# A change to a kernel

A Trainium2 kernel in raw Bass. Each change is traced through the code before it is run; then its result is given, and at the end why.

## The inputs

From the reference program:

~~~python
kernel_name = 'mk_gnn_preln_d4_gnn_r32_5c0426'
~~~

The reference program's inputs, by name, type and shape:

~~~text
x: float32 [3125, 128]
src: int32 [100000]
dst: int32 [100000]
L0_gnn_W: float32 [128, 128]
L0_gnn_b: float32 [128]
L1_gnn_Ws: float32 [3, 128, 128]
L1_gnn_Wd: float32 [3, 128, 128]
L1_gnn_att_s: float32 [3, 4, 32]
L1_gnn_att_d: float32 [3, 4, 32]
L1_gnn_b: float32 [3, 128]
L2_gnn_M_w: float32 [128, 256]
L2_gnn_M_b: float32 [128]
L2_gnn_U_w: float32 [128, 1664]
L2_gnn_U_b: float32 [128]
L2_gnn_bn_gamma: float32 [128]
L2_gnn_bn_beta: float32 [128]
L3_gnn_W1_neigh: float32 [128, 128]
L3_gnn_W1_root: float32 [128, 128]
L3_gnn_b1: float32 [128]
L3_gnn_W2_neigh: float32 [128, 128]
L3_gnn_W2_root: float32 [128, 128]
L3_gnn_b2: float32 [128]
~~~

## The kernel

This version passes the check below. Parts that the changes do not touch are left out, as marked.

~~~python
from contextlib import ExitStack
import concourse.bass as bass
from concourse import mybir
ALU = mybir.AluOpType
ACT = mybir.ActivationFunctionType
F32 = mybir.dt.float32
BF16 = mybir.dt.bfloat16
F16 = mybir.dt.float16
I32 = mybir.dt.int32
P = 128
D = 128
H = 4
C = D // H
HC = C + 1
GATW = H * HC
BIG = 1.5e38
NEG_SLOPE, GAT_EPS = 0.2, 1e-16
LN_EPS, BN_EPS, STD_EPS, PNA_DELTA = 1e-5, 1e-5, 1e-30, 2.5
MEAN0, GAT, PNA, MEAN1, MEAN2 = "mean0", "gat", "pna", "mean1", "mean2"
KINDS = [MEAN0, GAT, GAT, GAT, PNA, MEAN1, MEAN2]
# ... lines 21 to 26 stand in the diff
        self.number, self.kind = number, kind
        self.steps = 7 if kind == PNA else 14
        self.by_pe = 2 if kind in (MEAN0, MEAN1, MEAN2) else 0
# ... lines 30 to 32 left out
        self.table_w = H * HC + 2 * H if kind == GAT else D
        self.step_w = {PNA: 3 * D, GAT: self.table_w}.get(kind, D)
        self.gather_at = D if kind == PNA else 0
        self.state_w = {PNA: 4 * D, GAT: GATW + H}.get(kind, D)
# ... lines 37 to 46 left out
        self.small0 = b.small0 + (12 * b.groups if b.kind == GAT else 0) if b else 0
        self.exps0 = b.exps0 + (b.groups if b.kind == GAT else 0) if b else 0
# ... lines 49 to 53 left out
def build(nc, x, src, dst, W0, b0, Ws, Wd, att_s, att_d, gat_b, M_w, M_b, U_w, U_b, gamma, beta,
          W1n, W1r, b1, W2n, W2r, b2, out):
    N, E = x.shape[0], src.shape[0]
# ... lines 57 to 62 stand in the diff
    LAST_LANE = E - (P - 1) * LANE
    HI = NN // P
    assert N == NP * NT and NP <= P and 0 < LAST_LANE <= LANE and LANE % (14 * SLOTS) == 0
    passes = []
    for n, kind in enumerate(KINDS):
        passes.append(Pass(n, kind, LANE, passes[-1] if passes else None))
    GMAX = max(SLOTS * p.steps * p.step_w for p in passes)
    RMAX = max(ROWS_SLOTS * p.steps * p.state_w for p in passes)
    TW = max(p.table_w for p in passes)
    with ExitStack() as ctx:
        def sb(name, shape, dt=F32):
# ... lines 74 to 76 left out
        def sem(name):
            return ctx.enter_context(nc.semaphore(name))
        table_d = {w: nc.dram_tensor(f"table{w}", (NN, w), F32).ap() for w in {p.table_w for p in passes}}
# ... lines 80 to 85 left out
        xt = sb("xt", [P, NT, D])
        hT = sb("hT", [P, NT, P])
        root = sb("root", [P, NT, D])
# ... lines 89 to 100 left out
        ones = sb("ones", [P, P])
        before = sb("before", [P, P])
# ... lines 103 to 108 left out
        tmp = sb("tmp", [P, 4, NT])
        start = sb("start_s", [P, NT])
        last = sb("last_s", [P, NT])
        has = sb("has", [P, NT])
        nohas = sb("nohas", [P, NT])
        hrec = sb("hrec", [P, NT])
        cbias = sb("cbias", [P, NT])
# ... lines 116 to 119 left out
        stats = sb("stats", [P, NT, 6])
        mv = sb("mv", [P, NT, 2])
        rstd = sb("rstd", [P, NT])
        wT = sb("wT", [P, 16, D])
        w_att = sb("w_att", [P, 3, GATW + H])
        w_sage = sb("w_sage", [P, 2, 2 * D])
        rowb = sb("rowb", [P, 10, D])
        B0, BG, BM, BU, BGAM, BBET, B1, B2 = 0, 1, 4, 5, 6, 7, 8, 9
        eps = sb("eps", [P, 2])
# ... lines 129 to 137 left out
        sm = sb("sm", [P, 3, NT, 2 * H])
        rden = sb("rden", [P, NT, H])
        bn = sb("bn", [P, 3, D])
# ... lines 141 to 144 left out
        psY = [ps(f"psY{i}", [P, 512]) for i in range(2)]
# ... lines 146 to 148 left out
        psS = ps("psS", [P, 512])
# ... lines 150 to 166 left out
        def ytab(p):
            return ring[:, 0:NT * p.table_w].rearrange("p (t w) -> p t w", w=p.table_w)
# ... lines 169 to 172 left out
        aggT = ring[:, NT * 4 * D:NT * 4 * D + 8 * P].rearrange("p (a w) -> p a w", a=2)
        rest = ring[:, NT * (TW + D):NT * (2 * TW + D)].rearrange("p (t w) -> p t w", w=TW)
        assert NT * (2 * TW + D) <= GMAX and NT * 4 * D + 8 * P <= GMAX + RMAX
        def ends(p):
            return ring[:, 0:NT * p.state_w].rearrange("p (t w) -> p t w", w=p.state_w)
# ... lines 178 to 180 left out
        crossed = side[:, 0:NT * (GATW + H)].rearrange("p (t w) -> p t w", w=GATW + H)
        hbn = side[:, 0:NT * D].rearrange("p (t w) -> p t w", w=D)
# ... lines 183 to 193 left out
        var_rdy, std_rdy = sem("var_rdy"), sem("std_rdy")
        u_rdy = sem("u_rdy")
        hT_ps, hT_rdy = sem("hT_ps"), sem("hT_rdy")
        y_ps, y_rdy = sem("y_ps"), sem("y_rdy")
        table_out = sem("table_out")
# ... lines 199 to 221 left out
        laneT_ps = sem("laneT_ps")
        laneE_in, laneE_rdy = sem("laneE_in"), sem("laneE_rdy")
# ... lines 224 to 237 stand in the diff
                 (w_raw[:, 3:16, :], U_w.rearrange("o (k d) -> o k d", d=D)),
                 (w_att[:, :, 0:D], Ws.rearrange("l k n -> k l n")),
# ... lines 240 to 244 left out
                 (rowb[:, BG:BG + 3, :], gat_b.partition_broadcast(P))]
        loads += [(rowb[:, n, :], v.partition_broadcast(P))
                  for n, v in ((B0, b0), (BM, M_b), (BU, U_b), (BGAM, gamma), (BBET, beta), (B1, b1), (B2, b2))]
        block = ctx.enter_context(nc.Block())
        @block.sync
        def _(sp):
# ... lines 251 to 259 left out
            sp.dma_start(xt[0:NP, :, :], x.rearrange("(p t) d -> p t d", t=NT)).then_inc(x_in, 16)
# ... lines 261 to 264 left out
                         side[:, 0:LANE * H]).then_inc(zero_in, 16)
            sp.wait_ge(pe_src_rdy, 1)
# ... lines 267 to 274 stand in the diff
                lanes = rows_d[p.state_w].rearrange("(p j) w -> p j w", j=LANE)
                def broadcast(rnd, s):
# ... lines 277 to 295 left out
                if p.number == 0:
# ... lines 297 to 301 left out
                    sp.dma_start(start_d.rearrange("(p t) -> p t", t=NT), start[:]).then_inc(seg_out, 16)
                    sp.dma_start(last_d.rearrange("(p t) -> p t", t=NT), last[:]).then_inc(seg_out, 16)
# ... lines 304 to 314 stand in the diff
        def _(pool):
            pool.memset(ident[:], 0.0).then_inc(const_step, 1)
# ... lines 317 to 326 left out
            pool.iota(node_id[:], [[1, NT]], base=0, channel_multiplier=NT,
                      allow_small_or_imprecise_dtypes=True).then_inc(const_rdy, 1)
# ... lines 329 to 343 stand in the diff
                                            in_offset=bass.IndirectOffsetOnAxis(ap=dfirst_i[:, 0:1], axis=0)
# ... lines 345 to 369 left out
                pool.wait_ge(laneT_ps, p.number + 1)
# ... lines 371 to 377 stand in the diff
            act.wait_ge(src_in, 32)
            act.wait_ge(lanes_rdy, 1)
# ... lines 380 to 393 stand in the diff
                        act.wait_ge(y_rdy, 2 * NT * p.number + 10 * (b + 1))
                        nc.scalar.copy(table_s[:, 5 * b:5 * b + 5, 0, 0:w], ytab(p)[:, 5 * b:5 * b + 5, :]).then_inc(hi_rdy, 1)
# ... lines 396 to 398 left out
                def window(rnd, s):
                    at = bass.ds(rnd * (SLOTS * p.steps) + s * p.steps, p.steps)
                    z = s % SLOTS
                    nc.scalar.copy(src_win[:, z, 0:p.steps], src_i[:, at]).then_inc(src_rdy, 1)
                    nc.scalar.copy(keep_win[:, z, :, 0:p.steps], keep[:, :, at]).then_inc(keep_rdy, 1)
                def fetch(rnd, s, final=False):
# ... lines 405 to 411 left out
                    for k in range(p.by_pe):
                        ins = nc.scalar.copy(rows[:, p.by_dma + k, p.gather_at:p.gather_at + p.table_w],
                                             psY[k][:, 0:p.table_w])
                    ins.then_inc(fetched_rdy, 1)
                def group(rnd, s, final):
# ... lines 417 to 421 left out
                    if p.kind == GAT:
                        act.wait_ge(small, rnd * (12 * SLOTS) + (p.small0 + 12 * s + 9))
                        nc.scalar.activation(cw_b[:], d_b[:], ACT.Exp).then_inc(exp_rdy, 1)
                    elif p.kind == PNA:
                        rows = gathered_rows(p, s)
                        act.wait_ge(gathered[s], p.gathered(rnd))
                        nc.scalar.activation(rows[:, :, 0:D], rows[:, :, D:2 * D], ACT.Square).then_inc(sq_rdy, 1)
# ... lines 429 to 433 left out
                window(0, 0)
# ... lines 435 to 441 stand in the diff
                with act.Fori(1, p.rounds - 1, 1) as rnd:
# ... lines 443 to 446 left out
                if p.number == 0:
                    act.wait_ge(ln_in, 1)
                    nc.scalar.activation(amp[:], deg[:], ACT.Ln, bias=1.0).then_inc(ln_rdy, 1)
                if p.kind == GAT:
# ... lines 451 to 467 stand in the diff
        def _(pe):
            pe.wait_ge(const_rdy, 5)
            pe.wait_ge(w_in, 16 * len(loads))
            for b in range(4):
                if b >= 2:
                    pe.wait_ge(wT_rdy, b - 1)
                for k in range(4):
                    ins = nc.tensor.transpose(psT[b % 2][:, k * P:(k + 1) * P], w_raw[:, 4 * b + k, :], ident[:])
                ins.then_inc(wT_ps, 1)
# ... lines 477 to 479 left out
            nc.tensor.transpose(psS[0:2 * LANE // 14, 0:P], lane_x[:, 0, 0:2 * LANE // 14], ident[:]).then_inc(pe_src_ps, 1)
# ... lines 481 to 490 stand in the diff
                w = {MEAN0: wT[:, 0, :], GAT: w_att[:, g % 3, :], PNA: wT[:, 1:3, :].rearrange("p a d -> p (a d)"),
                     MEAN1: w_sage[:, 0, :], MEAN2: w_sage[:, 1, :]}[p.kind]
                for t in range(NT):
                    pe.wait_ge(hT_rdy, 7 * p.number + t // 4 + 1)
                    if t >= 2:
                        pe.wait_ge(y_rdy, 2 * NT * p.number + 2 * (t - 1))
                    nc.tensor.matmul(psY[t % 2][:, 0:w.shape[1]], hT[:, t, :], w, start=True, stop=True).then_inc(y_ps, 1)
                def fetch(rnd):
                    for s in range(SLOTS):
                        for k in range(p.by_pe):
# ... lines 501 to 503 left out
                            for t in range(NT):
                                if k == 0:
                                    pe.wait_ge(is_src_rdy, rnd * (NT * SLOTS) + (NT * (p.pe_groups0 + s) + t + 1))
                                for c in range(3):
                                    ins = nc.tensor.matmul(psY[k][:, 0:p.table_w], is_src[:, t, k * P:(k + 1) * P],
                                                           table_s[:, t, c, 0:p.table_w],
                                                           start=(t == 0 and c == 0), stop=(t == NT - 1 and c == 2))
                        ins.then_inc(fetched, 1)
                        if p.number == 0:
                            count(rnd, s)
                pe.wait_ge(y_rdy, 2 * NT * (p.number + 1))
                if p.by_pe:
                    pe.wait_ge(split_rdy, p.splits0 + 5)
                if p.number == 0:
                    pe.wait_ge(cleared, 5)
                    nc.tensor.matmul(psH[0:HI, 0:P], zeros_b[:, 0:HI], zeros_b[:], start=True, stop=False,
                                     skip_group_check=True)
                    def count(rnd, s):
                        pe.wait_ge(onehot_rdy, rnd * (2 * SLOTS) + 2 * (s + 1))
                        for k in range(p.steps):
                            ins = nc.tensor.matmul(psH[0:HI, 0:P], onehot[:, s % 2, k, P:P + HI],
                                                   onehot[:, s % 2, k, 0:P], start=False, stop=False,
                                                   skip_group_check=True)
                        ins.then_inc(counted, 1)
# ... lines 528 to 531 left out
                if p.number == 0:
                    nc.tensor.matmul(psH[0:HI, 0:P], zeros_b[:, 0:HI], zeros_b[:], start=False, stop=True,
                                     skip_group_check=True).then_inc(counted, 1)
                    pe.wait_ge(sums_rdy, 1)
                    nc.tensor.matmul(psS[:, 0:1], before[:], tmp[:, 0, NT - 1:NT], start=True, stop=True).then_inc(base_ps, 1)
                    pe.wait_ge(pick_rdy, 1)
                    for t in range(NT):
                        ins = nc.tensor.matmul(psS[:, 32 + t:33 + t], pick_t(t), ones[:, 0:1], start=True, stop=True)
                    ins.then_inc(cross_ps, 1)
# ... lines 541 to 545 left out
                for k in range(parts):
                    frm = lane_x[:, k, :] if p.kind == GAT else state_rows(p, 1)[:, p.steps - 1, k * D:(k + 1) * D]
                    ins = nc.tensor.transpose(psL[:, k * P:(k + 1) * P], frm, ident[:])
                ins.then_inc(laneT_ps, 1)
                pe.wait_ge(laneS_rdy, p.number + 1)
                for k in range(parts):
                    ins = nc.tensor.transpose(psZ[:, k * P:(k + 1) * P], lane_s[:, k, :], ident[:])
                ins.then_inc(laneZ_ps, 1)
                pe.wait_ge(Z_rdy, p.number + 1)
                for t in range(NT):
                    if t >= 2:
                        pe.wait_ge(node_rdy, NT * p.number + t - 1)
# ... lines 558 to 566 stand in the diff
                                ins = nc.tensor.transpose(psT[t % 2][:, k * P:(k + 1) * P],
                                                          ends(p)[:, t, k * D:(k + 1) * D], ident[:])
                            ins.then_inc(aggT_ps, 1)
                        if t >= 1:
                            v = t - 1
                            if v >= 2:
                                pe.wait_ge(pna_rdy, v - 1)
# ... lines 574 to 591 stand in the diff
        def _(dve):
            v = nc.vector
            chain = [0]
            def link(ins):
                chain[0] += 1
                ins.then_inc(dve_chain, 1)
                dve.wait_ge(dve_chain, chain[0])
# ... lines 599 to 607 stand in the diff
            v.memset(side[:], 0.0).then_inc(cleared, 1)
            v.memset(zeros_b[:], 0.0).then_inc(cleared, 1)
            v.memset(eps[:, 0:1], LN_EPS)
            v.memset(eps[:, 1:2], STD_EPS)
            link(v.memset(ones[:], 1.0))
# ... lines 613 to 623 left out
            v.tensor_copy(dlast[:, 0, :], dst_i[:, LANE - 1:LANE].broadcast_to([P, P])).then_inc(dl_rdy, 1)
            for b in range(4):
                dve.wait_ge(wT_ps, b + 1)
                v.tensor_copy(wT[:, 4 * b:4 * b + 4, :], psT[b % 2][:].rearrange("p (k d) -> p k d", d=D)).then_inc(wT_rdy, 1)
# ... lines 628 to 641 left out
            link(v.tensor_scalar(node_c[:], node_id[:], -float(MID), None, ALU.add))
            v.tensor_scalar(lane_x[:, 0, 0:2 * LANE // 14].rearrange("p (g m) -> p g m", m=2),
                            src_i[:].rearrange("p (g n) -> p g n", n=14)[:, :, 12:14], -float(MID), None,
                            ALU.add).then_inc(pe_cols, 1)
            dve.wait_ge(pe_src_ps, 1)
# ... lines 647 to 669 stand in the diff
                w = p.table_w
                def split(b):
                    if p.by_pe and 1 <= b <= 5:
                        at = slice(5 * b - 5, 5 * b)
                        dve.wait_ge(hi_rdy, p.splits0 + b)
                        dve.wait_ge(y_rdy, 2 * NT * p.number + 10 * b)
                        v.tensor_tensor(rest[:, at, 0:w], y[:, at, :], table_s[:, at, 0, 0:w], ALU.subtract).then_inc(rest_rdy, 1)
                    if p.by_pe and b >= 2:
                        at = slice(5 * b - 10, 5 * b - 5)
                        dve.wait_ge(mid_rdy, p.splits0 + b - 1)
                        v.tensor_tensor(table_s[:, at, 2, 0:w], rest[:, at, 0:w], table_s[:, at, 1, 0:w],
                                        ALU.subtract).then_inc(split_rdy, 1)
                for t in range(NT):
                    dve.wait_ge(y_ps, NT * p.number + t + 1)
                    pt = psY[t % 2]
                    if p.kind == GAT:
                        v.tensor_copy(y[:, t, 0:GATW].rearrange("p (h c) -> p h c", h=H)[:, :, 0:C],
                                      pt[:, 0:D].rearrange("p (h c) -> p h c", h=H)).then_inc(y_rdy, 1)
                        v.tensor_copy(y[:, t, GATW:GATW + 2 * H], pt[:, D:D + 2 * H]).then_inc(y_rdy, 1)
                    elif p.kind == MEAN0:
                        v.tensor_copy(y[:, t, :], pt[:, 0:D]).then_inc(y_rdy, 1)
                        v.tensor_copy(root[:, t, :], pt[:, 0:D]).then_inc(y_rdy, 1)
                    else:
                        bias = {PNA: BM, MEAN1: B1, MEAN2: B2}[p.kind]
                        v.tensor_copy(y[:, t, :], pt[:, 0:D]).then_inc(y_rdy, 1)
                        v.tensor_tensor(root[:, t, :], pt[:, D:2 * D], rowb[:, bias, :], ALU.add).then_inc(y_rdy, 1)
# ... lines 696 to 699 left out
                if p.kind == GAT:
                    dve.wait_ge(ad_in, 16 * (g + 1))
                    link(v.tensor_tensor(ad_lane, ad_lane, over_heads(fresh[:], H), ALU.mult))
                    dve.wait_ge(ad_first_in, 16 * (g + 1))
                    link(v.tensor_copy(ad_lane[:, 0, :], ad_first[:, GATW + H:GATW + 2 * H]))
                    for h in range(H):
# ... lines 706 to 715 stand in the diff
                    if type(rnd) is not int or rnd > 0 or s > 0:
# ... lines 717 to 723 left out
                def group(rnd, s, final=False):
# ... lines 725 to 728 left out
                    at = rnd * (SLOTS * p.steps * p.ops)
# ... lines 730 to 745 left out
                    if p.kind == GAT:
# ... lines 747 to 751 left out
                        v.tensor_tensor(e_b[:], rows[:, :, GATW:GATW + H], ad_lane[:, edges, :], ALU.add).then_inc(small, 1)
# ... lines 753 to 759 left out
                        v.tensor_tensor(d_b[:, 0, :, :], m_b[:, 0:14, :], over_heads(kw[:, 1, :], H), ALU.min).then_inc(small, 1)
                        after(7)
                        v.tensor_tensor(d_b[:, 0, :, :], d_b[:, 0, :, :], m_b[:, 1:15, :], ALU.subtract).then_inc(small, 1)
                        v.tensor_tensor(d_b[:, 1, :, :], e_b[:], m_b[:, 1:15, :], ALU.subtract).then_inc(small, 1)
                    if type(rnd) is not int or rnd > 0 or s >= ROWS_SLOTS:
                        dve.wait_ge(rows_out[r], rnd * (SLOTS // ROWS_SLOTS * 16) + (p.rows0 + s // ROWS_SLOTS * 16))
                    if p.kind == GAT:
                        v.tensor_copy(state[:, :, GATW:GATW + H], m_b[:, 1:15, :]).then_inc(small, 1)
# ... lines 768 to 802 left out
                if p.number == 0:
# ... lines 804 to 823 left out
                    v.tensor_copy(start_i[:], tmp[:, 1, :]).then_inc(index_rdy, 1)
# ... lines 825 to 839 left out
                if p.kind == GAT:
# ... lines 841 to 846 left out
                    num, den, mx = (psL[:, k * P:(k + 1) * P] for k in range(3))
# ... lines 848 to 851 left out
                    v.tensor_tensor(lane_e[:, 1, :], mx, lane_s[:, 2, :], ALU.subtract).then_inc(laneE_in, 1)
# ... lines 853 to 861 left out
                    link(v.tensor_copy(z[:, :, C:HC], heads[1][:, :, 0:1]))
                    v.tensor_copy(Z[:, GATW:GATW + H], heads[2][:, :, 0]).then_inc(Z_rdy, 1)
                else:
                    dve.wait_ge(laneT_ps, p.number + 1)
                    parts = 4 if p.kind == PNA else 1
                    for k in range(parts):
                        f, o0, o1 = (same[:, 0, :], ALU.mult, ALU.add) if k < 2 else (same[:, 1, :], ALU.min, ALU.max)
                        ins = v.tensor_tensor_scan(lane_s[:, k, :], f, psL[:, k * P:(k + 1) * P], 0.0, o0, o1)
                    ins.then_inc(laneS_rdy, 1)
# ... lines 871 to 940 stand in the diff
                        link(v.tensor_tensor(o, pt[:, 3 * D:4 * D], rowb[:, BU, :], ALU.add))
# ... lines 942 to 962 stand in the diff
def kernel(**inputs):
# ... lines 964 to 978 left out
~~~

## The check

Each version is built for the chip and then run in the instruction-level simulator with its race detector on. The run must end, and the outputs must be finite and agree with the reference within bounds. A version can fail by a data race, a semaphore race, a deadlock, NaN or inf, wrong values, a read of memory that it has not written, or a refusal by the build. The simulator fills memory that was never written with NaN and refuses most reads of bytes that still belong to an earlier tile.

## Change 1, to the kernel above

~~~diff
--- before.py
+++ after.py
@@ -21,6 +21,7 @@
 GAT_FIRST, PNA_PASS, OUT_PASS = 1, 4, 6
 NORMED = [0, 1, 4, 5]
 SLOTS = 4
+BT = 5
 ROWS_SLOTS = 2
 class Pass:
     def __init__(self, number, kind, lane, before):
@@ -57,6 +58,7 @@
     NT = 25
     NP = N // NT
     NN = P * NT
+    NB = NT // BT
     MID = N // 2
     LANE = 784
     EP = P * LANE
@@ -224,14 +226,15 @@
         laneS_rdy = sem("laneS_rdy")
         laneZ_ps, Z_rdy = sem("laneZ_ps"), sem("Z_rdy")
         node_ps, node_rdy = sem("node_ps"), sem("node_rdy")
-        ends_in = sem("ends_in")
+        ends_in = [sem(f"ends_in{b}") for b in range(NB)]
         ga_in, ga_rdy = sem("ga_in"), sem("ga_rdy")
         ln_in, ln_rdy = sem("ln_in"), sem("ln_rdy")
         sd_in, sd_rdy = sem("sd_in"), sem("sd_rdy")
         agg_rdy = sem("agg_rdy")
         aggT_ps, aggT_rdy = sem("aggT_ps"), sem("aggT_rdy")
         pna_ps, pna_rdy = sem("pna_ps"), sem("pna_rdy")
-        bn_in, bn_ps, bn_sq_in, bn_sq = sem("bn_in"), sem("bn_ps"), sem("bn_sq_in"), sem("bn_sq")
+        bn_dev = sem("bn_dev")
+        bn_ps, bn_sq_in, bn_sq = sem("bn_ps"), sem("bn_sq_in"), sem("bn_sq")
         bn_var, bn_std = sem("bn_var"), sem("bn_std")
         done, stored = sem("done"), sem("stored")
         loads = [(w_raw[:, 0, :], W0), (w_raw[:, 1, :], M_w[:, 0:D]), (w_raw[:, 2, :], M_w[:, D:2 * D]),
@@ -267,8 +270,10 @@
             sp.dma_start(pe_src_d.rearrange("(k p) -> k p", p=P), pe_src).then_inc(pe_src_out, 16)
             sp.wait_ge(pe_src_out, 16)
             for p in passes:
-                sp.wait_ge(y_rdy, 2 * NT * (p.number + 1))
-                sp.dma_start(table_d[p.table_w].rearrange("(p t) w -> p t w", t=NT), ytab(p)).then_inc(table_out, 16)
+                for b in range(NB):
+                    sp.wait_ge(y_rdy, 2 * NT * p.number + 2 * BT * (b + 1))
+                    sp.dma_start(table_d[p.table_w].rearrange("(p t) w -> p t w", t=NT)[:, BT * b:BT * (b + 1), :],
+                                 ytab(p)[:, BT * b:BT * (b + 1), :]).then_inc(table_out, 16)
                 if p.kind == GAT:
                     sp.wait_ge(ad_scattered, 16 * NT * (p.number - GAT_FIRST + 1))
                     sp.dma_start(ad_lane, start_ad_d[0:EP, :].rearrange("(p j) h -> p j h", p=P)).then_inc(ad_in, 16)
@@ -304,11 +309,13 @@
                     sp.wait_ge(seg_out, 32)
                     sp.dma_start(bc_start, start_d.partition_broadcast(P)).then_inc(seg_in, 16)
                     sp.dma_start(bc_last, last_d.partition_broadcast(P)).then_inc(seg_in, 16)
-            sp.wait_ge(done, 1)
-            sp.dma_start(out.rearrange("(p t) d -> p t d", t=NT), xt[0:NP, :, :]).then_inc(stored, 16)
-            sp.wait_ge(stored, 16)
+            for b in range(NB):
+                sp.wait_ge(done, b + 1)
+                sp.dma_start(out.rearrange("(p t) d -> p t d", t=NT)[:, BT * b:BT * (b + 1), :],
+                             xt[0:NP, BT * b:BT * (b + 1), :]).then_inc(stored, 16)
+            sp.wait_ge(stored, 16 * NB)
             sp.wait_ge(zero_in, 16)
-            sp.wait_ge(table_out, 16 * len(passes))
+            sp.wait_ge(table_out, 16 * NB * len(passes))
             for r in range(ROWS_SLOTS):
                 sp.wait_ge(rows_out[r], passes[-1].rows0 + passes[-1].groups // ROWS_SLOTS * 16)
         @block.gpsimd
@@ -329,15 +336,15 @@
             for p in passes:
                 g = p.number - GAT_FIRST
                 if p.kind == GAT:
-                    pool.wait_ge(y_rdy, 2 * NT * (p.number + 1))
                     pool.wait_ge(zero_in, 16)
                     if g:
                         pool.wait_ge(ad_in, 16 * g)
                     for t in range(NT):
+                        pool.wait_ge(y_rdy, 2 * NT * p.number + 2 * (t + 1))
                         pool.indirect_dma_start(out=start_ad_d, out_offset=bass.IndirectOffsetOnAxis(
                             ap=start_i[:, t:t + 1], axis=0), in_=ytab(p)[:, t, GATW + H:GATW + 2 * H],
                             in_offset=None).then_inc(ad_scattered, 16)
-                pool.wait_ge(table_out, 16 * (p.number + 1))
+                pool.wait_ge(table_out, 16 * NB * (p.number + 1))
                 table = table_d[p.table_w]
                 if p.kind == GAT:
                     pool.indirect_dma_start(out=ad_first[:, 0:p.table_w], out_offset=None, in_=table,
@@ -371,7 +378,7 @@
                 for t in range(NT):
                     pool.indirect_dma_start(out=ends(p)[:, t, :], out_offset=None, in_=rows_d[p.state_w],
                                             in_offset=bass.IndirectOffsetOnAxis(ap=end_i[:, t:t + 1], axis=0)
-                                            ).then_inc(ends_in, 16)
+                                            ).then_inc(ends_in[t // BT], 16)
         @block.scalar
         def _(act):
             norm = 0
@@ -380,14 +387,20 @@
             for p in passes:
                 if p.number in NORMED:
                     norm += 1
-                    act.wait_ge(var_rdy, norm)
-                    nc.scalar.activation(rstd[:], mv[:, :, 1], ACT.Sqrt, bias=eps[:, 0:1]).then_inc(std_rdy, 1)
+                def deviation(b):
+                    if p.number in NORMED and b < NB:
+                        at = slice(BT * b, BT * (b + 1))
+                        act.wait_ge(var_rdy, NB * (norm - 1) + b + 1)
+                        nc.scalar.activation(rstd[:, at], mv[:, at, 1], ACT.Sqrt, bias=eps[:, 0:1]).then_inc(std_rdy, 1)
+                deviation(0)
+                deviation(1)
                 for b in range(7):
                     k = min(4, NT - 4 * b)
                     act.wait_ge(hT_ps, 7 * p.number + b + 1)
                     nc.scalar.activation(hT[:, 4 * b:4 * b + k, :],
                                          psT[b % 2][:, 0:k * P].rearrange("f (t n) -> f t n", n=P),
                                          ACT.Relu).then_inc(hT_rdy, 1)
+                    deviation(b + 2)
                 for b in range(6 if p.by_pe else 0):
                     w = p.table_w
                     if b < 5:
@@ -435,7 +448,7 @@
                 window(0, 1)
                 if p.by_pe:
                     act.wait_ge(split_rdy, p.splits0 + 5)
-                    act.wait_ge(table_out, 16 * (p.number + 1))
+                    act.wait_ge(table_out, 16 * NB * (p.number + 1))
                     fetch(0, 0)
                 for s in range(SLOTS):
                     group(0, s, False)
@@ -451,17 +464,25 @@
                     g = p.number - GAT_FIRST
                     act.wait_ge(laneE_in, g + 1)
                     nc.scalar.activation(lane_e[:], lane_e[:], ACT.Exp).then_inc(laneE_rdy, 1)
-                    act.wait_ge(ga_in, g + 1)
-                    nc.scalar.activation(sm[:, 1, :, :], sm[:, 1, :, :], ACT.Exp).then_inc(ga_rdy, 1)
+                    for b in range(NB):
+                        at = slice(BT * b, BT * (b + 1))
+                        act.wait_ge(ga_in, NB * g + b + 1)
+                        nc.scalar.activation(sm[:, 1, at, :], sm[:, 1, at, :], ACT.Exp).then_inc(ga_rdy, 1)
                 if p.kind == PNA:
-                    act.wait_ge(sd_in, 1)
-                    nc.scalar.activation(ends(p)[:, :, 0:D], ends(p)[:, :, 0:D], ACT.Sqrt,
-                                         bias=eps[:, 1:2]).then_inc(sd_rdy, 1)
                     for t in range(NT):
+                        if t % BT == 0:
+                            at = slice(t, t + BT)
+                            act.wait_ge(sd_in, t // BT + 1)
+                            nc.scalar.activation(ends(p)[:, at, 0:D], ends(p)[:, at, 0:D], ACT.Sqrt,
+                                                 bias=eps[:, 1:2]).then_inc(sd_rdy, 1)
                         act.wait_ge(aggT_ps, t + 1)
                         if t >= 2:
                             act.wait_ge(pna_ps, t - 1)
                         nc.scalar.copy(aggT[:, t % 2, :], psT[t % 2][:]).then_inc(aggT_rdy, 1)
+                    for b in range(NB):
+                        at = slice(BT * b, BT * (b + 1))
+                        act.wait_ge(bn_dev, b + 1)
+                        nc.scalar.activation(root[:, at, :], hbn[:, at, :], ACT.Square).then_inc(bn_sq_in, 1)
                     act.wait_ge(bn_var, 1)
                     nc.scalar.activation(bn[:, 2, :], bn[:, 1, :], ACT.Sqrt, bias=eps[:, 0:1]).then_inc(bn_std, 1)
         @block.tensor
@@ -481,10 +502,10 @@
             pe.wait_ge(wT_rdy, 4)
             for p in passes:
                 g = p.number - GAT_FIRST
-                pe.wait_ge(u_rdy, p.number + 1)
                 for b in range(7):
                     if b >= 2:
                         pe.wait_ge(hT_rdy, 7 * p.number + b - 1)
+                    pe.wait_ge(u_rdy, NB * p.number + min(4 * b + 3, NT - 1) // BT + 1)
                     for t in range(4 * b, min(4 * b + 4, NT)):
                         ins = nc.tensor.transpose(psT[b % 2][:, (t % 4) * P:(t % 4 + 1) * P], u[:, t, :], ident[:])
                     ins.then_inc(hT_ps, 1)
@@ -558,9 +579,13 @@
                     nc.tensor.matmul(psY[t % 2][:, 0:p.state_w], pick_t(t), Z[:, 0:p.state_w],
                                      start=True, stop=True).then_inc(node_ps, 1)
                 if p.kind == PNA:
-                    pe.wait_ge(agg_rdy, 1)
+                    def node_sum(t):
+                        pe.wait_ge(pna_rdy, t + 1)
+                        return nc.tensor.matmul(psS[:, 0:D], ones[0:NP, :], hbn[0:NP, t, :], start=(t == 0), stop=(t == NT - 1))
                     for t in range(NT + 1):
                         if t < NT:
+                            pe.wait_ge(agg_rdy, t // BT + 1)
+                            pe.wait_ge(sd_rdy, t // BT + 1)
                             if t >= 2:
                                 pe.wait_ge(aggT_rdy, t - 1)
                             for k in range(4):
@@ -574,18 +599,16 @@
                             nc.tensor.matmul(psY[v % 2][:, 3 * D:4 * D], hT[:, v, :], wT[:, 3, :], start=True, stop=True)
                             pe.wait_ge(aggT_rdy, v + 1)
                             for k, c in enumerate((3, 0, 1, 2)):
-                                for f in range(3):
-                                    ins = nc.tensor.matmul(psY[v % 2][:, f * D:(f + 1) * D],
-                                                           aggT[:, v % 2, k * P:(k + 1) * P], wT[:, 4 + 4 * f + c, :],
-                                                           start=(k == 0 and f == 0), stop=(k == 3 and f == 2),
-                                                           skip_group_check=True)
+                                ins = nc.tensor.matmul(psY[v % 2][:, 0:3 * D].rearrange("n (f d) -> n f d", d=D),
+                                                       aggT[:, v % 2, k * P:(k + 1) * P], wT[:, 4 + c:16:4, :],
+                                                       start=(k == 0), stop=(k == 3), skip_group_check=True)
                             ins.then_inc(pna_ps, 1)
-                    pe.wait_ge(bn_in, 1)
+                            if v >= 2:
+                                node_sum(v - 2)
+                    node_sum(NT - 2)
+                    node_sum(NT - 1).then_inc(bn_ps, 1)
                     for t in range(NT):
-                        ins = nc.tensor.matmul(psS[:, 0:D], ones[0:NP, :], hbn[0:NP, t, :], start=(t == 0), stop=(t == NT - 1))
-                    ins.then_inc(bn_ps, 1)
-                    pe.wait_ge(bn_sq_in, 1)
-                    for t in range(NT):
+                        pe.wait_ge(bn_sq_in, t // BT + 1)
                         ins = nc.tensor.matmul(psS[:, D:2 * D], ones[0:NP, :], root[0:NP, t, :], start=(t == 0), stop=(t == NT - 1))
                     ins.then_inc(bn_sq, 1)
         @block.vector
@@ -599,9 +622,24 @@
             def over_heads(a, n):
                 return a.unsqueeze(len(a.shape)).broadcast_to(list(a.shape) + [n])
             def over_feats(a):
-                return a.unsqueeze(2).broadcast_to([P, NT, D])
-            def over_tiles(a):
-                return a.unsqueeze(1).broadcast_to([P, NT, D])
+                return a.unsqueeze(2).broadcast_to([P, a.shape[1], D])
+            def over_tiles(a, n):
+                return a.unsqueeze(1).broadcast_to([P, n, D])
+            def moments(b):
+                for t in range(BT * b, BT * (b + 1)):
+                    ins = v.bn_stats(stats[:, t, :], xt[:, t, :])
+                link(ins)
+                for t in range(BT * b, BT * (b + 1)):
+                    ins = v.bn_aggr(mv[:, t, :], stats[:, t, :])
+                ins.then_inc(var_rdy, 1)
+            def normalize(norm, b):
+                at = slice(BT * b, BT * (b + 1))
+                dve.wait_ge(std_rdy, NB * norm + b + 1)
+                link(v.reciprocal(rstd[:, at], rstd[:, at]))
+                for t in range(BT * b, BT * (b + 1)):
+                    ins = v.tensor_scalar(u[:, t, :], xt[:, t, :], mv[:, t, 0:1], rstd[:, t:t + 1],
+                                          ALU.subtract, ALU.mult)
+                ins.then_inc(u_rdy, 1)
             v.memset(dst_i[:], N).then_inc(cleared, 1)
             v.memset(src_i[:], 0).then_inc(cleared, 1)
             v.memset(xt[:], 0.0).then_inc(cleared, 1)
@@ -647,23 +685,14 @@
             v.tensor_copy(pe_src, psS[0:2 * LANE // 14, 0:P]).then_inc(pe_src_rdy, 1)
             dve.wait_ge(x_in, 16)
             dve.wait_ge(zero_in, 16)
-            norm = 0
             for p in passes:
                 g = p.number - GAT_FIRST
-                if p.number in NORMED:
-                    norm += 1
-                    for t in range(NT):
-                        ins = v.bn_stats(stats[:, t, :], xt[:, t, :])
-                    link(ins)
-                    for t in range(NT):
-                        ins = v.bn_aggr(mv[:, t, :], stats[:, t, :])
-                    ins.then_inc(var_rdy, 1)
-                    dve.wait_ge(std_rdy, norm)
-                    link(v.reciprocal(rstd[:], rstd[:]))
-                    for t in range(NT):
-                        ins = v.tensor_scalar(u[:, t, :], xt[:, t, :], mv[:, t, 0:1], rstd[:, t:t + 1],
-                                              ALU.subtract, ALU.mult)
-                    ins.then_inc(u_rdy, 1)
+                if p.number == 0:
+                    for b in range(NB + 1):
+                        if b < NB:
+                            moments(b)
+                        if b:
+                            normalize(0, b - 1)
                 y = ytab(p)
                 if p.kind == GAT:
                     link(v.memset(y[:, :, C:GATW:HC], 1.0))
@@ -706,10 +735,19 @@
                         ins = v.tensor_tensor_scan(ad_lane[:, :, h], keep[:, 0, :], ad_lane[:, :, h], 0.0, ALU.mult, ALU.add)
                         link(ins)
                     link(v.memset(m_b[:, 0, :], 0.0))
+                if p.kind == GAT and g == 2:
+                    link(v.tensor_tensor(xt[:], xt[:], over_tiles(rowb[:, BG + g, :], NT), ALU.add))
+                if p.kind == PNA:
+                    dve.wait_ge(y_rdy, 2 * NT * (p.number + 1))
+                    link(v.tensor_tensor(root[:], root[:], over_feats(has[:]), ALU.mult))
+                    link(v.tensor_tensor(xt[:], xt[:], over_tiles(rowb[:, BBET, :], NT), ALU.add))
+                if p.kind == MEAN2:
+                    dve.wait_ge(y_rdy, 2 * NT * (p.number + 1))
+                    link(v.tensor_tensor(xt[:], xt[:], root[:], ALU.add))
                 if p.number:
                     for r in range(ROWS_SLOTS):
                         dve.wait_ge(rows_out[r], p.rows0)
-                dve.wait_ge(table_out, 16 * (p.number + 1))
+                dve.wait_ge(table_out, 16 * NB * (p.number + 1))
                 v.memset(state_rows(p, 1)[:, p.steps - 1, :], 0.0).then_inc(updated, 1)
                 def one_hots(rnd, s):
                     n = p.by_pe * P
@@ -871,70 +909,84 @@
                     dve.wait_ge(laneZ_ps, p.number + 1)
                     v.tensor_copy(Z[:, 0:p.state_w], psZ[:, 0:p.state_w]).then_inc(Z_rdy, 1)
                 en = ends(p)
-                dve.wait_ge(ends_in, 16 * NT * (p.number + 1))
-                for t in range(NT):
-                    dve.wait_ge(node_ps, NT * p.number + t + 1)
-                    pt = psY[t % 2]
+                def node_states(b):
+                    dve.wait_ge(ends_in[b], 16 * BT * (p.number + 1))
+                    for t in range(BT * b, BT * (b + 1)):
+                        dve.wait_ge(node_ps, NT * p.number + t + 1)
+                        pt = psY[t % 2]
+                        if p.kind == GAT:
+                            v.tensor_copy(crossed[:, t, :], pt[:, 0:p.state_w]).then_inc(node_rdy, 1)
+                        elif p.kind == PNA:
+                            v.tensor_tensor(en[:, t, 0:2 * D], pt[:, 0:2 * D], en[:, t, 0:2 * D], ALU.add)
+                            v.scalar_tensor_tensor(en[:, t, 2 * D:4 * D], pt[:, 2 * D:4 * D], cbias[:, t:t + 1],
+                                                   en[:, t, 2 * D:4 * D], ALU.add, ALU.max).then_inc(node_rdy, 1)
+                        else:
+                            v.tensor_tensor(en[:, t, :], pt[:, 0:D], en[:, t, :], ALU.add).then_inc(node_rdy, 1)
+                    dve.wait_ge(node_rdy, NT * p.number + BT * (b + 1))
                     if p.kind == GAT:
-                        v.tensor_copy(crossed[:, t, :], pt[:, 0:p.state_w]).then_inc(node_rdy, 1)
-                    elif p.kind == PNA:
-                        v.tensor_tensor(en[:, t, 0:2 * D], pt[:, 0:2 * D], en[:, t, 0:2 * D], ALU.add)
-                        v.scalar_tensor_tensor(en[:, t, 2 * D:4 * D], pt[:, 2 * D:4 * D], cbias[:, t:t + 1],
-                                               en[:, t, 2 * D:4 * D], ALU.add, ALU.max).then_inc(node_rdy, 1)
-                    else:
-                        v.tensor_tensor(en[:, t, :], pt[:, 0:D], en[:, t, :], ALU.add).then_inc(node_rdy, 1)
-                dve.wait_ge(node_rdy, NT * (p.number + 1))
-                if p.kind in (MEAN0, MEAN1, MEAN2):
-                    link(v.tensor_tensor(en, en, over_feats(hrec[:]), ALU.mult))
+                        at = slice(BT * b, BT * (b + 1))
+                        me, mc = en[:, at, GATW:GATW + H], crossed[:, at, GATW:GATW + H]
+                        link(v.tensor_tensor(sm[:, 0, at, 0:H], mc, over_heads(cbias[:, at], H), ALU.add))
+                        link(v.tensor_tensor(sm[:, 0, at, H:2 * H], sm[:, 0, at, 0:H], me, ALU.max))
+                        link(v.tensor_tensor(sm[:, 1, at, 0:H], me, sm[:, 0, at, H:2 * H], ALU.subtract))
+                        v.tensor_tensor(sm[:, 1, at, H:2 * H], sm[:, 0, at, 0:H], sm[:, 0, at, H:2 * H],
+                                        ALU.subtract).then_inc(ga_in, 1)
+                def layer_out(b):
+                    at = slice(BT * b, BT * (b + 1))
+                    e, x_, r_ = en[:, at, :], xt[:, at, :], root[:, at, :]
+                    if p.kind in (MEAN0, MEAN1, MEAN2):
+                        link(v.tensor_tensor(e, e, over_feats(hrec[:, at]), ALU.mult))
+                    if p.kind == MEAN0:
+                        link(v.tensor_tensor(e, e, r_, ALU.add))
+                        link(v.scalar_tensor_tensor(x_, e, 0.0, x_, ALU.max, ALU.add))
+                    if p.kind == MEAN1:
+                        v.tensor_tensor(u[:, at, :], e, r_, ALU.add).then_inc(u_rdy, 1)
+                    if p.kind == MEAN2:
+                        v.tensor_tensor(x_, x_, e, ALU.add).then_inc(done, 1)
+                    if p.kind == GAT:
+                        dve.wait_ge(ga_rdy, NB * g + b + 1)
+                        c_ = crossed[:, at, :]
+                        es = e[:, :, 0:GATW].rearrange("p t (h c) -> p t h c", h=H)
+                        cs = c_[:, :, 0:GATW].rearrange("p t (h c) -> p t h c", h=H)
+                        v.tensor_tensor(es, es, over_heads(sm[:, 1, at, 0:H], HC), ALU.mult)
+                        link(v.tensor_tensor(cs, cs, over_heads(sm[:, 1, at, H:2 * H], HC), ALU.mult))
+                        link(v.tensor_tensor(e[:, :, 0:GATW], e[:, :, 0:GATW], c_[:, :, 0:GATW], ALU.add))
+                        rd = rden[:, at, :]
+                        link(v.tensor_scalar(rd, es[:, :, :, C], GAT_EPS, None, ALU.add))
+                        link(v.reciprocal(rd, rd))
+                        link(v.tensor_tensor(rd, rd, over_heads(has[:, at], H), ALU.mult))
+                        ub = u[:, at, :]
+                        link(v.tensor_tensor(ub.rearrange("p t (h c) -> p t h c", h=H), es[:, :, :, 0:C],
+                                             over_heads(rd, C), ALU.mult))
+                        if g < 2:
+                            v.tensor_tensor(ub, ub, over_tiles(rowb[:, BG + g, :], BT), ALU.add).then_inc(u_rdy, 1)
+                        else:
+                            link(v.tensor_tensor(x_, x_, ub, ALU.add))
+                    if p.kind == PNA:
+                        sq, sm_, mx, nm = (e[:, :, k * D:(k + 1) * D] for k in range(4))
+                        hb = hbn[:, at, :]
+                        v.tensor_tensor(sq, sq, over_feats(hrec[:, at]), ALU.mult)
+                        link(v.tensor_tensor(sm_, sm_, over_feats(hrec[:, at]), ALU.mult))
+                        v.tensor_tensor(mx, mx, over_feats(has[:, at]), ALU.mult)
+                        link(v.tensor_tensor(hb, sm_, sm_, ALU.mult))
+                        v.tensor_tensor(nm, nm, over_feats(has[:, at]), ALU.mult)
+                        link(v.tensor_tensor(sq, sq, hb, ALU.subtract))
+                        v.tensor_scalar(sq, sq, 0.0, None, ALU.max).then_inc(sd_in, 1)
+                        v.tensor_tensor(sm_, sm_, r_, ALU.add)
+                        link(v.tensor_tensor(mx, mx, r_, ALU.add))
+                        v.tensor_tensor(nm, r_, nm, ALU.subtract).then_inc(agg_rdy, 1)
                 if p.kind == MEAN0:
                     link(v.tensor_tensor(root[:], root[:], over_feats(nohas[:]), ALU.mult))
-                    link(v.tensor_tensor(en, en, root[:], ALU.add))
-                    link(v.tensor_tensor(en, en, over_tiles(rowb[:, B0, :]), ALU.add))
-                    link(v.tensor_scalar(en, en, 0.0, None, ALU.max))
-                    link(v.tensor_tensor(xt[:], xt[:], en, ALU.add))
-                if p.kind == MEAN1:
-                    v.tensor_tensor(u, en, root[:], ALU.add).then_inc(u_rdy, 1)
-                if p.kind == MEAN2:
-                    link(v.tensor_tensor(en, en, root[:], ALU.add))
-                    v.tensor_tensor(xt[:], xt[:], en, ALU.add).then_inc(done, 1)
-                if p.kind == GAT:
-                    me, mc = en[:, :, GATW:GATW + H], crossed[:, :, GATW:GATW + H]
-                    link(v.tensor_tensor(sm[:, 0, :, 0:H], mc, over_heads(cbias[:], H), ALU.add))
-                    link(v.tensor_tensor(sm[:, 0, :, H:2 * H], sm[:, 0, :, 0:H], me, ALU.max))
-                    link(v.tensor_tensor(sm[:, 1, :, 0:H], me, sm[:, 0, :, H:2 * H], ALU.subtract))
-                    v.tensor_tensor(sm[:, 1, :, H:2 * H], sm[:, 0, :, 0:H], sm[:, 0, :, H:2 * H], ALU.subtract).then_inc(ga_in, 1)
-                    dve.wait_ge(ga_rdy, g + 1)
-                    es = en[:, :, 0:GATW].rearrange("p t (h c) -> p t h c", h=H)
-                    cs = crossed[:, :, 0:GATW].rearrange("p t (h c) -> p t h c", h=H)
-                    link(v.tensor_tensor(es, es, over_heads(sm[:, 1, :, 0:H], HC), ALU.mult))
-                    link(v.tensor_tensor(cs, cs, over_heads(sm[:, 1, :, H:2 * H], HC), ALU.mult))
-                    link(v.tensor_tensor(en[:, :, 0:GATW], en[:, :, 0:GATW], crossed[:, :, 0:GATW], ALU.add))
-                    link(v.tensor_scalar(rden[:], es[:, :, :, C], GAT_EPS, None, ALU.add))
-                    link(v.reciprocal(rden[:], rden[:]))
-                    link(v.tensor_tensor(rden[:], rden[:], over_heads(has[:], H), ALU.mult))
-                    uh = u.rearrange("p t (h c) -> p t h c", h=H)
-                    link(v.tensor_tensor(uh, es[:, :, :, 0:C], over_heads(rden[:], C), ALU.mult))
-                    ins = v.tensor_tensor(u, u, over_tiles(rowb[:, BG + g, :]), ALU.add)
-                    if g < 2:
-                        ins.then_inc(u_rdy, 1)
-                    else:
-                        link(ins)
-                        link(v.tensor_tensor(xt[:], xt[:], u, ALU.add))
+                    link(v.tensor_tensor(root[:], root[:], over_tiles(rowb[:, B0, :], NT), ALU.add))
+                next_normed = p.number + 1 in NORMED
+                for b in range(NB + 2):
+                    if b < NB:
+                        node_states(b)
+                    if 1 <= b <= NB:
+                        layer_out(b - 1)
+                        if next_normed and p.kind != PNA:
+                            moments(b - 1)
                 if p.kind == PNA:
-                    sq, sm_, mx, nm = (en[:, :, k * D:(k + 1) * D] for k in range(4))
-                    link(v.tensor_tensor(sm_, sm_, over_feats(hrec[:]), ALU.mult))
-                    link(v.tensor_tensor(sq, sq, over_feats(hrec[:]), ALU.mult))
-                    link(v.tensor_tensor(hbn, sm_, sm_, ALU.mult))
-                    link(v.tensor_tensor(sq, sq, hbn, ALU.subtract))
-                    v.tensor_scalar(sq, sq, 0.0, None, ALU.max).then_inc(sd_in, 1)
-                    link(v.tensor_tensor(root[:], root[:], over_feats(has[:]), ALU.mult))
-                    link(v.tensor_tensor(sm_, sm_, root[:], ALU.add))
-                    link(v.tensor_tensor(mx, mx, over_feats(has[:]), ALU.mult))
-                    link(v.tensor_tensor(mx, mx, root[:], ALU.add))
-                    link(v.tensor_tensor(nm, nm, over_feats(has[:]), ALU.mult))
-                    link(v.tensor_tensor(nm, root[:], nm, ALU.subtract))
-                    dve.wait_ge(sd_rdy, 1)
-                    v.tensor_copy(tmp[:, 0, 0:1], tmp[:, 1, 0:1]).then_inc(agg_rdy, 1)
                     for t in range(NT):
                         dve.wait_ge(pna_ps, t + 1)
                         pt, o = psY[t % 2], hbn[:, t, :]
@@ -942,21 +994,25 @@
                         link(v.tensor_tensor(o, pt[:, 0:D], o, ALU.add))
                         link(v.scalar_tensor_tensor(o, pt[:, D:2 * D], amp[:, t:t + 1], o, ALU.mult, ALU.add))
                         v.scalar_tensor_tensor(o, pt[:, 2 * D:3 * D], att[:, t:t + 1], o, ALU.mult, ALU.add).then_inc(pna_rdy, 1)
-                    dve.wait_ge(pna_rdy, NT)
-                    v.tensor_scalar(hbn, hbn, float(N) ** -0.5, None, ALU.mult).then_inc(bn_in, 1)
-                    dve.wait_ge(bn_in, 1)
                     dve.wait_ge(bn_ps, 1)
                     link(v.tensor_scalar(bn[:, 0, :], psS[:, 0:D], 1.0 / N, None, ALU.mult))
-                    link(v.tensor_tensor(hbn, hbn, over_tiles(bn[:, 0, :]), ALU.subtract))
-                    v.tensor_tensor(root[:], hbn, hbn, ALU.mult).then_inc(bn_sq_in, 1)
+                    for b in range(NB):
+                        hb = hbn[:, BT * b:BT * (b + 1), :]
+                        v.tensor_tensor(hb, hb, over_tiles(bn[:, 0, :], BT), ALU.subtract).then_inc(bn_dev, 1)
+                    dve.wait_ge(bn_dev, NB)
                     dve.wait_ge(bn_sq, 1)
-                    v.tensor_scalar(bn[:, 1, :], psS[:, D:2 * D], 1.0 / N, None, ALU.mult).then_inc(bn_var, 1)
+                    v.tensor_scalar(bn[:, 1, :], psS[:, D:2 * D], 1.0 / N, 1.0 / N, ALU.mult, ALU.mult).then_inc(bn_var, 1)
                     dve.wait_ge(bn_std, 1)
                     link(v.reciprocal(bn[:, 1, :], bn[:, 2, :]))
-                    link(v.tensor_tensor(bn[:, 1, :], bn[:, 1, :], rowb[:, BGAM, :], ALU.mult))
-                    link(v.tensor_tensor(hbn, hbn, over_tiles(bn[:, 1, :]), ALU.mult))
-                    link(v.tensor_tensor(hbn, hbn, over_tiles(rowb[:, BBET, :]), ALU.add))
-                    link(v.tensor_tensor(xt[:], xt[:], hbn, ALU.add))
+                    link(v.scalar_tensor_tensor(bn[:, 1, :], bn[:, 1, :], float(N) ** -0.5, rowb[:, BGAM, :], ALU.mult, ALU.mult))
+                    for b in range(NB):
+                        at = slice(BT * b, BT * (b + 1))
+                        link(v.tensor_tensor(hbn[:, at, :], hbn[:, at, :], over_tiles(bn[:, 1, :], BT), ALU.mult))
+                        link(v.tensor_tensor(xt[:, at, :], xt[:, at, :], hbn[:, at, :], ALU.add))
+                        moments(b)
+                if next_normed:
+                    for b in range(NB):
+                        normalize(NORMED.index(p.number + 1), b)
 _INS = ["x", "src", "dst", "L0_gnn_W", "L0_gnn_b", "L1_gnn_Ws", "L1_gnn_Wd", "L1_gnn_att_s", "L1_gnn_att_d", "L1_gnn_b",
         "L2_gnn_M_w", "L2_gnn_M_b", "L2_gnn_U_w", "L2_gnn_U_b", "L2_gnn_bn_gamma", "L2_gnn_bn_beta",
         "L3_gnn_W1_neigh", "L3_gnn_W1_root", "L3_gnn_b1", "L3_gnn_W2_neigh", "L3_gnn_W2_root", "L3_gnn_b2"]
~~~

### Trace

1. Hunks in order.
 - `BT = 5`, `NB = 5`; `ends_in` becomes five semaphores; `bn_in` becomes `bn_dev`.
 - SP: the table store is cut into five DMAs per pass (`table_out` now 80 per pass); the output store is cut into five on `done`.
 - Pool: the `start_ad_d` scatter waits per tile on `y_rdy`; the end gathers count on `ends_in[t // BT]`.
 - ACT: `deviation(b)` on `rstd`/`mv`; batched `sm` exponentials; batched PNA Sqrt inside the aggT loop; the squares into `root` move here.
 - PE: `u_rdy` is waited per transpose block; `agg_rdy` and `sd_rdy` are waited per batch; the three U matmuls merge into one of 384 columns; the node sums into `psS` interleave.
 - DVE: `moments`, `normalize`, `node_states`, `layer_out`; residual adds to `xt` and the `root` scaling move early; BN is batched.

2. Table DMAs. DVE gives two `y_rdy` per tile in order, so `2 * NT * p.number + 2 * BT * (b + 1)` means tiles 0..5b+4 are written. For pass 0 the waits are 10, 20, 30, 40, 50; for pass 1 they are 60..100. The readers wait for the total, `16 * NB * (p.number + 1)`, 80 and then 160, and the next pass's stores come only after its y. The Trainium skill's DMA page warns about partial counts of DMAs sharing a semaphore; only full totals are waited on here. The Pool scatter of tile t waits for 2(t+1) increments, which covers both copies of that tile.

3. Could `deviation` deadlock in pass 0? ACT does batches 0 and 1 after `var_rdy` 1 and 2. DVE runs moments 0, moments 1, normalize 0, moments 2, normalize 1. PE block 0 (t 0..3) needs `u_rdy` 1 and block 1 (t 4..7) needs 2. ACT copies block 0, then does deviation 2, whose `var_rdy` 3 comes from moments 2. Block 2 (t to 11) needs 3, block 3 (t to 15) needs 4, block 5 (t to 23) needs 5, and deviations 3 and 4 follow blocks 1 and 2. The chain advances. For later norms all moments precede the first normalize, so it advances there too.

4. `ends_in[b]` receives five gathers of 16 per pass; the wait `16 * BT * (p.number + 1)` is a full total, 80 in pass 0.

5. GAT: does `u` of batch b clobber anything still needed? The definition of `u` is left out. Should it share `side` from offset 0, u batch b ends at 640(b+1) floats while `crossed` batch b+1 starts at 680(b+1), so unread batches stay clear. For other placements the printed lines do not tell.

6. psY at the turn of a pass. PE ends the node matmuls with tile 23 in `psY[1]` and tile 24 in `psY[0]`. The wait before tile t is `pe.wait_ge(node_rdy, NT * p.number + t - 1)`; before tile 24 this is 23, so tiles 0..22 are known read, tiles 23 and 24 not. For GAT and MEAN1, the next pass's matmuls follow its seven transpose blocks, the last waiting for `u_rdy` batch 5. That comes from `layer_out(4)`, after `node_states(4)` has read tiles 20..24. Those passes are ordered; where normalize gives `u_rdy`, it is later still.

7. What orders the same two banks inside the PNA pass? The old line was `pe.wait_ge(agg_rdy, 1)`, whose single increment DVE gave after all node tiles. Now PE goes straight from node tile 24 to the U loop:
 - t=0 waits `agg_rdy >= 1` and `sd_rdy >= 1`, then transposes `ends` tile 0 into `psT[0]`.
 - t=1 waits the same values, since 1 // 5 = 0, and transposes into `psT[1]`.
 - Then v=0. The `if v >= 2` wait on `pna_rdy` does not apply, so `nc.tensor.matmul(psY[v % 2][:, 3 * D:4 * D], hT[:, v, :], ...)` writes `psY[0]`.

8. When does DVE give `agg_rdy` 1 and `sd_in` 1? The loop is `node_states(0)`; `node_states(1)`, `layer_out(0)`; `node_states(2)`, `layer_out(1)`; and so on to `node_states(4)`, `layer_out(3)`, `layer_out(4)`. Both values come from `layer_out(0)`, after only tiles 0..9 were read. ACT's first Sqrt needs only `sd_in` 1, so `sd_rdy` 1 is equally early.
 Tile 24 reaches `psY[0]` when `node_rdy` shows tile 22 read, with DVE then inside `node_states(4)`. DVE still has to read tile 23, then tile 24: `v.tensor_tensor(en[:, t, 0:2 * D], pt[:, 0:2 * D], ...)` and the `scalar_tensor_tensor` on `pt[:, 2 * D:4 * D]`. The state is 512 wide, the whole bank.

9. Is there an indirect order? `aggT_rdy` 1 is waited only after the v=0 root matmul, and ACT's copy for it depends on `aggT_ps` and Sqrt batch 0, not on DVE's tile 24. `node_rdy` 25 is waited by DVE only. So the v=0 write to `psY[0]` columns 384..511 has no edge after DVE's tile-24 read of those columns. The next matmul, `psY[v % 2][:, 0:3 * D]`, overwrites the rest with only `aggT_rdy` 1 added. v=1 into `psY[1]` against tile 23 has the same lack: at t=2 `aggT_rdy` 1 and `agg_rdy` 1 are waited.
 The Trainium skill's PSUM page says the hardware neither arbitrates nor stalls when TensorE writes a bank another engine reads. PE has only eight transposes between the two writes, while DVE has two reads per tile, so overlap in time is likely too.

10. Remaining places. `sd_rdy` 2 at t=5: ACT reaches that Sqrt after copy 4, which needs `aggT_ps` 5 and `pna_ps` 3; PE has given both, so there is no cycle. The merged matmul uses 384 fp32 columns of one bank with `wT[:, 4 + c:16:4, :]`, three slices, within 512. `node_sum(v - 2)` waits for `pna_rdy` v-1, already met by DVE. BN algebra: sum/N/N equals the old variance, and gamma takes N to the -0.5; consistent. `xt` receives BBET, BG or `root` early, after its normalize has read it. `done` counts 1..5 in DVE order.

11. The forecast is a PSUM race in pass 4: the PE write of `psY[0]` for v=0 against the DVE read of node tile 24. The edge is missing on every schedule, so a race detector should report it before any wrong value is compared. Nothing earlier fails on the printed lines.

Verdict before the run: it fails with a data race (chance of passing: 5 in 100).

### Result

The version failed with a data race.

~~~text
PsumBankConflict: PSUM bank conflict (core 0): DVE READ(psY0) and the earlier PE WRITE(psY0) both use PSUM bank 2, partitions 0-31, and nothing orders them: the earlier instruction is PE instruction #9642 and engine DVE is only synchronized with PE instructions through #9633.
Prior Instruction I-8025 :  PE Matmult out=[dt.float32@psY0_set+384:[[512, 128], [1, 128]]] in=[dt.float32@wT_set+384:[[2048, 128], [1, 128]], dt.float32@hT_set:[[3200, 128], [1, 128]]] start_tensor_calc=True stop_tensor_calc=True tile_size=(128, 128) tile_position=(0, 0) 
Current Instruction I-18992 : DVE TensorTensor wait:S[node_ps]>=125 out=[dt.float32@ring_set+12288:[[17920, 128], [1, 256]]] in=[dt.float32@psY0_set:[[512, 128], [1, 256]], dt.float32@ring_set+12288:[[17920, 128], [1, 256]]] op=AluOpType.add 
~~~

## Trying a fix

Step 9 holds: PE instruction #9642 is the v=0 matmul at psY0+384, and the DVE read with `node_ps` >= 125 is tile 24. Between it and #9633 lie eight transposes. A repair needs `node_rdy` 125 before v=0, covering tile 23 for v=1.

~~~diff
--- before.py
+++ after.py
@@ -595,4 +595,6 @@
                         if t >= 1:
                             v = t - 1
+                            if v == 0:
+                                pe.wait_ge(node_rdy, NT * (p.number + 1))
                             if v >= 2:
                                 pe.wait_ge(pna_rdy, v - 1)
~~~

At v=0 PE now waits until all 25 node tiles of the pass are read, so both psY banks are free, while the transposes may still start early. DVE reaches count 125 without needing PE or ACT past that point, so no cycle appears. Later PSUM reuse goes through `pna_rdy` and `bn_sq_in`. The remaining risk is a fault in passes 4 to 6, in the batched norm or the left-out placement of `u`. Chance of passing: 83 in 100.

The patched version passed the check.

The run confirms that the wait at v=0 clears the reported race without a deadlock in the simulator; the patched version was not run on a chip. The patch cures the fault. It gives up the start of the U matmuls, and of the transposes behind them in PE's queue, before the last node tiles are read; the eight transposes of t=0 and t=1 may still run ahead. The count `node_rdy` 125 is one edge that serves, not the only one: a wait for `agg_rdy` 5, which `layer_out(4)` gives after `node_states(4)`, would order both banks as well.

## Why change 1 failed

Accesses of two engines to one PSUM bank in the same 32-partition quadrant need an ordering edge between them; here it is the edge from the read to the write that reuses the bank. The rule comes from the message and the Trainium skill's PSUM page. Before the change, `dve.wait_ge(node_rdy, NT * (p.number + 1))` stood ahead of the single `agg_rdy` increment. A chip is exposed too: even without a collision, a v=0 write that lands before DVE's read replaces tile 24's columns 384 to 511.

The trace in hindsight. Steps 7 to 9 decided the case and hold: the lost meaning of `agg_rdy`, its early first increment, and the absence of an indirect edge. Step 5 rested on the left-out definition of `u` and said so; the patched version leaves those lines unchanged, and it passed in the simulator. The second pair, v=1 against tile 23, is not named by the message but follows from the printed waits; in the patched version the same added wait orders it.

To carry over. When one "all done" semaphore is split into per-batch increments, list every buffer the old wait protected, and check that each reuse of such a buffer is still ordered after its last use, either by the increment that the reusing engine now waits for or by a separate wait such as the one on `node_rdy` here.
